# A change to a kernel

A Trainium2 kernel in raw Bass. Each change is traced through the code before it is run; then its result is given, and at the end why.

## The inputs

The reference program's inputs, by name, type and shape:

~~~text
x: float32 [4, 256, 256]
ctx_1024: float32 [4, 256, 128]
fside_BxSx2_0: float32 [4, 256, 2]
g_xattn: float32 [1]
g_ffn: float32 [1]
L0_xattn_Wq: float32 [256, 256]
L0_xattn_Wkv: float32 [128, 512]
L0_xattn_Wout: float32 [256, 256]
L0_xattn_bout: float32 [256]
L0_ffn_router_weight: float32 [64, 256]
L0_ffn_gate_up_proj: float32 [64, 256, 192]
L0_ffn_down_proj: float32 [64, 96, 256]
~~~

## The kernel

This version passes the check below. Parts that the changes do not touch are left out, as marked.

~~~python
from contextlib import ExitStack
import concourse.bass as bass
from concourse import mybir
P = 128
F32 = mybir.dt.float32
BF16 = mybir.dt.bfloat16
U32 = mybir.dt.uint32
I32 = mybir.dt.int32
ALU = mybir.AluOpType
ACT = mybir.ActivationFunctionType
AX = mybir.AxisListType
PARTS = 64
PROD = 48
MAXROWS = 50
VCOLS = 32
LAG = 3
DEN = 8
ACCS = 4
FINAL = 8
RING = 16
CHUNK = 2
TOPK = 8
TWO_PI = 6.283185307179586
PI_F = 3.1415925
MAGIC = 12582912.0
def need(eng, sem, value):
    if isinstance(value, int) and value <= 0:
        return
    eng.wait_ge(sem, value)
def hold(eng, sem, value):
    eng.wait_ge(sem, value)
    eng.nop(nofuse=True)
class Links:
    def __init__(self, eng, sem, base):
        self.eng, self.sem, self.base, self.n = eng, sem, base, 0
    def link(self, ins):
        self.n += 1
        ins.then_inc(self.sem, 1)
        hold(self.eng, self.sem, self.base + self.n)
def two_part(v):
    hi = float(int(v * 256)) / 256
    return hi, v - hi
def flamingo(nc, x, ctx_1024, fside_BxSx2_0, g_xattn, g_ffn, L0_xattn_Wq, L0_xattn_Wkv, L0_xattn_Wout,
             L0_xattn_bout, L0_ffn_router_weight, L0_ffn_gate_up_proj, L0_ffn_down_proj, out):
    B, N, D = x.shape
    CD = ctx_1024.shape[2]
    HD = 8
    H = D // HD
    T = B * N
    NT = T // P
    TB = N // P
    G = H // 4
    E, _, I2 = L0_ffn_gate_up_proj.shape
    I = I2 // 2
    C = P
    DC = D // P
    ROW = D + E + 4
    ID = D + E
    ITEMS = B * G
    SCALE = float(HD) ** -0.5
    NSC = TB * TOPK
    HALF = HD // 4
    LATE = E // 4
    ROUND_IN = 16 * RING // CHUNK
    assert LATE == RING and E == 4 * RING
    assert (N, D, CD, H, E, I, TB, G, DC, HALF) == (256, 256, 128, 32, 64, 96, 2, 8, 2, 2)
    xf = x.rearrange("b n d -> (b n) d").rearrange("(t p) d -> p t d", p=P)
    of = out.rearrange("b n d -> (b n) d").rearrange("(t p) d -> p t d", p=P)
    ctxf = ctx_1024.rearrange("b n d -> (b n) d").rearrange("(t p) d -> p t d", p=P)
    posf = fside_BxSx2_0.rearrange("b n d -> (b n) d").rearrange("(t p) d -> p t d", p=P)
    wgu_src = L0_ffn_gate_up_proj.rearrange("e (p c) f -> p e (c f)", c=DC)
    wd_src = L0_ffn_down_proj.rearrange("e i h -> i e h")
    slots = nc.dram_tensor("slots", [E * C, ROW], F32, kind="Internal").ap()
    acc = [nc.dram_tensor(f"acc{a}", [T + P, D], F32, kind="Internal").ap() for a in range(ACCS)]
    with ExitStack() as ctx:
        arena = (nc.sbuf_base + 63) // 64 * 64
        top = [arena]
        def at(name, shape, dt, offset):
            return nc.alloc_sbuf_tensor_at(name, shape, dt, offset=offset)
        def sb(name, shape, dt):
            n = 4 if dt != BF16 else 2
            for s in shape[1:]:
                n *= s
            here = top[0]
            top[0] = (here + n + 31) // 32 * 32
            return at(name, shape, dt, here)
        def sem(name):
            return ctx.enter_context(nc.semaphore(name))
        def psum(name, shape, dt):
            return ctx.enter_context(nc.psum_tensor(name, shape, dt))
# ... lines 91 to 105 left out
        top[0] = end_of_weights
        xall = sb("xall", [P, NT, D], F32)
        identf = sb("identf", [P, P], F32)
        identb = sb("identb", [P, P], BF16)
        before = sb("before", [P, P], BF16)
# ... lines 111 to 113 left out
        slot_i = sb("slot_i", [P, TB * E], I32)
        ids = sb("ids", [P, NT], I32)
        half_neg = sb("half_neg", [P, NT], F32)
        gates = sb("gates", [P, 4], F32)
        wrT = sb("wrT", [P, DC, E], F32)
        stat2 = sb("stat2", [P, TB, 6], F32)
# ... lines 120 to 154 left out
        wout = sb("wout", [P, DC * D], F32)
        pos = sb("pos", [P, NT, 2], F32)
        cosT = sb("cosT", [P, NT, HD], F32)
        sinT = sb("sinT", [P, NT, HD], F32)
        nmax = sb("nmax", [P, 2, TB, 4], F32)
        rden = sb("rden", [P, TB, 4], F32)
        stat1 = sb("stat1", [P, NT, 6], F32)
        mv1 = sb("mv1", [P, NT, 2], F32)
        rstd1 = sb("rstd1", [P, NT], F32)
        end_attn = top[0]
        assert end_attn <= nc.sbuf_usable_end, (end_attn, nc.sbuf_usable_end)
        top[0] = shared
        xe = sb("xe", [P, RING, ROW], F32)
        ye = sb("ye", [P, ACCS, D], F32)
        xeT = sb("xeT", [P, 2, DC * C], F32)
        hsb = sb("hsb", [P, 2, I], F32)
        sg = sb("sg", [P, 2, I], F32)
        hT = sb("hT", [P, 2, C], F32)
        assert top[0] <= nc.sbuf_usable_end
        fin = [at(f"fin{a}", [P, NT, D], F32, arena + a * NT * D * 4) for a in range(ACCS)]
        ctxall = at("ctxall", [P, NT, CD], F32, late - 4 * NT * CD)
        rw = at("rw", [E, D], F32, late - 4 * NT * CD - 4 * D)
        ang_at = late - 4 * NT * CD - 4 * D - 6 * NT * 4 * 4
        ang, turns, red, cosr, over = (at(f"angle{i}", [P, NT, 4], F32, ang_at + i * NT * 4 * 4) for i in range(5))
        zrow = at("zrow", [P, ROW], F32, (ang_at - 4 * ROW) // 32 * 32)
        early = LATE - 8
# ... lines 181 to 193 left out
        wkv_in, wq_in, wout_in = sem("wkv_in"), sem("wq_in"), sem("wout_in")
        wd_in = [sem(f"wd_in{i}") for i in range(4)]
        wgu_in = [sem(f"wgu_in{i}") for i in range(LATE // 8)]
        wgu_late = sem("wgu_late")
        acc_done = [sem(f"acc_done{a}") for a in range(ACCS)]
        slots_filled, acc_filled = sem("slots_filled"), sem("acc_filled")
        consts, zrow_ready = sem("consts"), sem("zrow_ready")
        table_links, sin_done, tables = sem("table_links"), sem("sin_done"), sem("tables")
        rw_T, wrT_ready = sem("rw_T"), sem("wrT_ready")
        stats1, rstd1_ready, gates_ready = sem("stats1"), sem("rstd1_ready"), sem("gates_ready")
        stat_links = sem("stat_links")
        xn_ready, ctxc_ready = sem("xn_ready"), sem("ctxc_ready")
        psx_full, psx_free = sem("psx_full"), sem("psx_free")
        v_staged = sem("v_staged")
        q_rot, k_rot, rope_links = sem("q_rot"), sem("k_rot"), sem("rope_links")
        turn_links = sem("turn_links")
        split_links, split_done = sem("split_links"), sem("split_done")
        pads = sem("pads")
        t1_full, qk_ready = sem("t1_full"), sem("qk_ready")
        s_full, max_done, mhi_done, m_ready = sem("s_full"), sem("max_done"), sem("mhi_done"), sem("m_ready")
        t2_full, qm_ready = sem("t2_full"), sem("qm_ready")
        st_full, exp_done, pv_done = sem("st_full"), sem("exp_done"), sem("pv_done")
        ot_ready, rden_done, v_ready = sem("ot_ready"), sem("rden_done"), sem("v_ready")
        ot_turned, normed, biased = sem("ot_turned"), sem("normed"), sem("biased")
        x1_ready, stats2, rstd2_ready, y_ready = sem("x1_ready"), sem("stats2"), sem("rstd2_ready"), sem("y_ready")
        ln_links, route_links = sem("ln_links"), sem("route_links")
        nbest_ready, expl_ready, chosen_ready, idx_ready = (
            sem("nbest_ready"), sem("expl_ready"), sem("chosen_ready"), sem("idx_ready"))
        wrec_ready = sem("wrec_ready")
        weigh_links, weighed, seen_done = sem("weigh_links"), sem("weighed"), sem("seen_done")
        rows_ready = sem("rows_ready")
        scattered = sem("scattered")
        xe_in = [sem(f"xe_in{i}") for i in range(RING)]
        xeT_full, xeT_ready, gu_full, sg_ready, h_ready = (
            sem("xeT_full"), sem("xeT_ready"), sem("gu_full"), sem("sg_ready"), sem("h_ready"))
        hT_full, hT_ready, y_full, ye_ready = sem("hT_full"), sem("hT_ready"), sem("y_full"), sem("ye_ready")
        fin_in = [sem(f"fin_in{a}") for a in range(ACCS)]
        pool_links = sem("pool_links")
        fin_links, out_ready, out_done = sem("fin_links"), sem("out_ready"), sem("out_done")
        prep = ["ctxT", "xnT", "q", "kv0", "kv1"]
        SLOT = {0: ("ctxT", None, "xnT"), 1: ("q_a", None, "q"), 2: (None, None, "kv0"), 3: ("kv1", "attnT", "wout_a"),
                4: ("wout", None, None), 5: (None, "ynT", "logit"), 6: (None, None, "rank")}
        epi = ["attnT", "wout", "ynT", "logit", "rank"]
        SLOT_LAST = {3: (None, "attnT", "wout_a"), 4: ("wout", None, None), 5: ("ynT", "logit", None), 6: ("rank", None, None)}
        def jobs_of(names, slot):
            return [name for g in range(G) for name in slot.get(g, ()) if name in names]
        FIRST, MIDDLE, LAST, TAIL = jobs_of(prep, SLOT), jobs_of(prep + epi, SLOT), jobs_of(epi, SLOT_LAST), epi
        BASE1 = len(prep) + len(FIRST)
        BASE_LAST = BASE1 + (B - 2) * len(MIDDLE)
        BASE_TAIL = BASE_LAST + len(LAST)
        def use(region, b, name):
            if region == "pro":
                return ["ctxT", "kv0", "kv1", "xnT", "q"].index(name)
            if region == "first":
                return len(prep) + FIRST.index(name)
            if region == "middle":
                return BASE1 + (b - 1) * len(MIDDLE) + MIDDLE.index(name)
            if region == "last":
                return BASE_LAST + LAST.index(name)
            return BASE_TAIL + TAIL.index(name)
        def jobs_at(region, g):
            if region in ("last", "tail"):
                return SLOT_LAST.get(g, (None,) * 3) if region == "last" else (None,) * 3
            has = prep if region == "first" else prep + epi
            return [n if n and n.removesuffix("_a") in has else None for n in SLOT.get(g, (None,) * 3)]
        def item(region, b, g, back):
            if region == "tail" and g >= back:
                return None
            if g >= back:
                return b, g - back
            return None if region == "first" else (b - 1, g - back + G)
        def regions(eng, body):
            body("first", 0)
            with eng.Fori(1, B - 1) as b:
                body("middle", b)
            body("last", B - 1)
        def qm_by_act(region, g):
            return g >= 4 and region != "tail"
        def turn(eng, b, what, one, other, links, n):
            buf, done = (qsb, q_rot) if what == "q" else (ksb, k_rot)
            v = buf[:].rearrange("p (t h d) -> p t h d", t=TB, d=HD)
            pairs = buf[:].rearrange("p (t h f a) -> p t h f a", t=TB, h=H, a=2)
            crossed = other.rearrange("p (t h f a) -> p t h f a", t=TB, h=H, a=2)
            c = cosT[:, bass.ds(b * TB, TB), :].unsqueeze(2).to_broadcast([P, TB, H, HD])
            eng.tensor_tensor(one.rearrange("p (t h d) -> p t h d", t=TB, d=HD), v, c, ALU.mult)
            for o in range(2):
                s = sinT[:, bass.ds(b * TB, TB), o::2].unsqueeze(2).to_broadcast([P, TB, H, HD // 2])
                last = eng.tensor_tensor(crossed[:, :, :, :, o], pairs[:, :, :, :, 1 - o], s, ALU.mult)
            last.then_inc(links, 1)
            hold(eng, links, n)
            eng.tensor_tensor(buf[:], one, other, ALU.add).then_inc(done, 1)
        def acc_of(e):
            return e % ACCS if e < E - FINAL else ACCS - 2 + e % 2
        def additions(a, e):
            return sum(acc_of(x) == a for x in range(e))
        block = ctx.enter_context(nc.Block())
        @block.sync
        def _(sp):
            sp.dma_start(xall[:, 0:TB, :], xf[:, 0:TB, :]).then_inc(x_in, 16)
            sp.dma_start(ctxall[:, 0:TB, :], ctxf[:, 0:TB, :]).then_inc(ctx_in, 16)
            sp.dma_start(pos[:], posf).then_inc(pos_in, 16)
            sp.dma_start(wkv[:], L0_xattn_Wkv).then_inc(wkv_in, 16)
            sp.dma_start(wq[:], L0_xattn_Wq.rearrange("(p c) n -> p (c n)", c=DC)).then_inc(wq_in, 16)
            sp.dma_start(xall[:, TB:NT, :], xf[:, TB:NT, :]).then_inc(x_rest_in, 16)
            sp.dma_start(ctxall[:, TB:NT, :], ctxf[:, TB:NT, :]).then_inc(ctx_rest_in, 16)
            sp.dma_start(rw[:], L0_ffn_router_weight).then_inc(small_in, 16)
            sp.dma_start(gates[:, 0:1], g_xattn.partition_broadcast(P)).then_inc(small_in, 16)
            sp.dma_start(gates[:, 1:2], g_ffn.partition_broadcast(P)).then_inc(small_in, 16)
            sp.dma_start(boutg[:], L0_xattn_bout.partition_broadcast(P)).then_inc(small_in, 16)
            sp.dma_start(wout[:], L0_xattn_Wout.rearrange("(p c) n -> p (c n)", c=DC)).then_inc(wout_in, 16)
            sp.wait_ge(zrow_ready, 1)
            sp.dma_start(slots.rearrange("(e c) r -> c e r", c=C),
                         zrow[:].unsqueeze(1).to_broadcast([P, E, ROW])).then_inc(slots_filled, 16)
            for i in range(4):
                n = E // 4
                sp.dma_start(wd[0:I, i * n:(i + 1) * n, :], wd_src[:, i * n:(i + 1) * n, :]).then_inc(wd_in[i], 16)
            for a in range(ACCS):
                sp.dma_start(acc[a].rearrange("(t p) d -> p t d", p=P),
                             zrow[:, 0:D].unsqueeze(1).to_broadcast([P, NT + 1, D])).then_inc(acc_filled, 16)
            def load_gu(i):
                sp.dma_start(wgu[:, 8 * i:8 * i + 8, :], wgu_src[:, 8 * i:8 * i + 8, :]).then_inc(wgu_in[i], 16)
            for i in range(early // 8):
                load_gu(i)
            sp.wait_ge(ctxc_ready, B)
            sp.wait_ge(wrT_ready, 1)
            sp.wait_ge(sin_done, 1)
            sp.wait_ge(slots_filled, 16)
            sp.wait_ge(acc_filled, 16 * ACCS)
            load_gu(early // 8)
            sp.wait_ge(pv_done, ITEMS)
            sp.wait_ge(qm_ready, ITEMS)
            def load_piece(e):
                sp.dma_start(wgu[:, e:e + CHUNK, :], wgu_src[:, e:e + CHUNK, :]).then_inc(wgu_late, 16)
            sp.wait_ge(scattered, 16 * NSC * (B - 1))
            for e in range(RING, 2 * RING, CHUNK):
                load_piece(e)
            sp.wait_ge(wgu_late, ROUND_IN)
            for e in range(2 * RING, 3 * RING, CHUNK):
                load_piece(e)
            sp.wait_ge(scattered, 16 * NSC * B)
            def load_slots(e, r):
                sp.dma_start(xe[:, r, :], slots[bass.ds(e * C, C), :]).then_inc(xe_in[r], 16)
            for r in range(RING):
                load_slots(r, r)
            def reload(it, r):
                sp.wait_ge(acc_done[r % ACCS], 16 * ((RING // ACCS) * (it - 1) + r // ACCS + 1))
                load_slots(it * RING + r, r)
            sp.wait_ge(wgu_late, 2 * ROUND_IN)
            for r in range(RING):
                if r % CHUNK == 0:
                    load_piece(3 * RING + r)
                reload(1, r)
            with sp.Fori(2, E // RING) as it:
                for r in range(RING):
                    reload(it, r)
            for a in range(ACCS):
                sp.wait_ge(acc_done[a], 16 * additions(a, E))
                for h in range(2):
                    sp.dma_start(fin[a][:, h * 4:h * 4 + 4, :],
                                 acc[a].rearrange("(t p) d -> p t d", p=P)[:, h * 4:h * 4 + 4, :]).then_inc(fin_in[a], 16)
            for h in range(2):
                sp.wait_ge(out_ready, h + 1)
                sp.dma_start(of[:, h * 4:h * 4 + 4, :], xall[:, h * 4:h * 4 + 4, :]).then_inc(out_done, 16)
            sp.wait_ge(out_done, 32)
        @block.tensor
        def _(pe):
            pe.wait_ge(consts, 1)
            def bank_x(region, b, name):
                need(pe, psx_free, use(region, b, name))
            def do(region, b, name):
                name, _, half = name.partition("_")
                bank_x(region, b, name)
                tiles = (0,) if half else (1,) if region not in ("pro", "tail") else range(TB)
                if name == "xnT":
                    pe.wait_ge(xn_ready, TB * (b + 2))
                    for t in range(TB):
                        for c in range(DC):
                            last = pe.transpose(psX[:, (c * TB + t) * P:(c * TB + t + 1) * P], xn[:, t, c::DC], identf[:])
                elif name == "ctxT":
                    pe.wait_ge(ctxc_ready, b + 2)
                    for t in range(TB):
                        last = pe.transpose(psX[:, t * P:(t + 1) * P], ctxc[:, t, :], identf[:])
                elif name == "q":
                    for t in tiles:
                        for c in range(DC):
                            last = pe.matmul(psX[:, t * D:(t + 1) * D], xT[:, c, t * P:(t + 1) * P],
                                             wq[:, c * D:(c + 1) * D], start=(c == 0), stop=(c == DC - 1))
                elif name in ("kv0", "kv1"):
                    t = int(name[2])
                    last = pe.matmul(psX[:, 0:2 * D], ctxT[:, t * P:(t + 1) * P], wkv[:], start=True, stop=True)
                elif name == "attnT":
                    pe.wait_ge(normed, b * G)
                    for t in range(TB):
                        for c in range(DC):
                            last = pe.transpose(psX[:, (c * TB + t) * P:(c * TB + t + 1) * P], attn[:, t, c::DC], identf[:])
                elif name == "wout":
                    for t in tiles:
                        for c in range(DC):
                            last = pe.matmul(psX[:, t * D:(t + 1) * D], attnT[:, c, t * P:(t + 1) * P],
                                             wout[:, c * D:(c + 1) * D], start=(c == 0), stop=(c == DC - 1))
# ... lines 394 to 403 left out
                elif name == "rank":
                    pe.wait_ge(chosen_ready, b)
                    need(pe, seen_done, 2 * (b - 1))
                    pe.matmul(psX[:, 0:E], before[:], chosenb[:, 0, :], start=True, stop=False)
                    pe.matmul(psX[:, 0:E], onesb[:], seen[:], start=False, stop=True)
# ... lines 409 to 413 left out
            def t1(b, g, par):
                if g == 0:
                    pe.wait_ge(split_done, 2 * (b + 1))
                need(pe, qk_ready, b * G + g)
                for src, o in ((qsp, 0), (ksp, 2 * N)):
                    for ct in range(2):
                        for t in range(TB):
                            col = par * (TB * H * PARTS) + t * H * PARTS + (4 * g + 2 * ct) * PARTS
                            last = pe.transpose(psT1[:, o + ct * N + t * P:o + ct * N + (t + 1) * P],
                                                src[:, bass.ds(col, P)], identb[:])
                last.then_inc(t1_full, 1)
            def logits(b, g, j):
                t, ct = j % 2, j // 2
                need(pe, max_done, b * H + 4 * g + j - 1)
                pe.matmul(psS[t][:], qT[:, g % 4, ct * N + t * P:ct * N + (t + 1) * P], kT[:, g % 4, ct, :],
                          start=True, stop=True).then_inc(s_full, 1)
            def t2(b, g, par):
                hold(pe, m_ready, b * G + g + 1)
                for ct in range(2):
                    for t in range(TB):
                        col = par * (TB * H * PARTS) + t * H * PARTS + (4 * g + 2 * ct) * PARTS
                        last = pe.transpose(psT2[:, ct * N + t * P:ct * N + (t + 1) * P],
                                            qsp[:, bass.ds(col, P)], identb[:])
                last.then_inc(t2_full, 1)
            def shifted(b, g, j):
                h, ct = j % 2, j // 2
                if j == 0:
                    pe.wait_ge(qm_ready, b * G + g + 1)
                need(pe, exp_done, b * H + 4 * g + j - 1)
                for kc in range(TB):
                    last = pe.matmul(psST[h][:, kc * N:(kc + 1) * N],
                                     kT[:, g % 4, ct, h * N + kc * P:h * N + (kc + 1) * P],
                                     qm[:, g % 2, ct * N:(ct + 1) * N], start=True, stop=True)
                last.then_inc(st_full, 1)
            def pv(b, g):
                pe.wait_ge(exp_done, b * H + 4 * g + 4)
                need(pe, normed, b * G + g)
                if g == 0:
                    pe.wait_ge(v_ready, b + 1)
                for kc in range(TB):
                    for j in range(4):
                        last = pe.matmul(psO[32 * j:32 * j + 32, 0:N],
                                         vaug[:, kc, (4 * g + j) * VCOLS:(4 * g + j + 1) * VCOLS],
                                         probs[:, g % 2, (2 * j + kc) * N:(2 * j + kc + 1) * N],
                                         start=(kc == 0), stop=(kc == TB - 1))
                last.then_inc(pv_done, 1)
            def ot(b, g):
                pe.wait_ge(ot_ready, b * G + g + 1)
                for t in range(TB):
                    last = pe.transpose(ps_ot[:, t * P:(t + 1) * P], otsb[:, g % 2, t * P:(t + 1) * P], identf[:])
                last.then_inc(ot_turned, 1)
# ... lines 465 to 516 left out
            def batch(region, b):
                for g in range(G):
                    step(region, b, g)
# ... lines 520 to 527 left out
            def to_cols(e, par, r, rounds):
                pe.wait_ge(xe_in[r], 16 * rounds)
                need(pe, xeT_ready, e - 1)
                for c in range(DC):
                    last = pe.transpose(bank_xT[par][:, c * C:(c + 1) * C], xe[:, r, c:D:DC], identf[:])
                last.then_inc(xeT_full, 1)
            def gate_up(e, par):
                pe.wait_ge(xeT_ready, e + 1)
                need(pe, h_ready, e - 1)
                for c in range(DC):
                    last = pe.matmul(bank_gu[par][:, 0:I2], xeT[:, par, c * C:(c + 1) * C],
                                     wgu[:, e, c * I2:(c + 1) * I2], start=(c == 0), stop=(c == DC - 1))
                last.then_inc(gu_full, 1)
            def turn_h(e, par):
                pe.wait_ge(h_ready, e + 1)
                need(pe, hT_ready, e - 1)
                pe.transpose(bank_hT[par][0:I, 0:C], hsb[:, par, :], identf[:]).then_inc(hT_full, 1)
            def down(e, par):
                pe.wait_ge(hT_ready, e + 1)
                need(pe, ye_ready, e - 1)
                pe.matmul(bank_y[par][:, 0:D], hT[0:I, par, :], wd[0:I, e, :], start=True, stop=True).then_inc(y_full, 1)
            def estep(s, k, it=0):
                first, final = isinstance(s, int) and s < 1, isinstance(s, int) and s > E - 3
                if not final:
                    e = s + 2
                    to_cols(e, k % 2, (k + 2) % RING, it + (k + 2) // RING + 1)
                if not (isinstance(s, int) and (s + 1 < 0 or s + 1 >= E)):
                    gate_up(s + 1, (k + 1) % 2)
                if not (isinstance(s, int) and (s < 0 or s >= E)):
                    turn_h(s, k % 2)
                if not first:
                    down(s - 1, (k + 1) % 2)
            LOOPS = (E - 5) // RING
# ... lines 561 to 569 left out
        def _(act):
            def take_ctx(b):
                act.copy(ctxc[:], ctxall[:, bass.ds(b * TB, TB), :]).then_inc(ctxc_ready, 1)
            def do(region, b, name):
                if name in (None, "q_a", "wout_a", "wout", "logit", "rank"):
                    return
                act.wait_ge(psx_full, use(region, b, name) + 1)
                if name in ("xnT", "ynT"):
# ... lines 578 to 591 left out
            def evac_qk(n, slot):
                act.wait_ge(t1_full, n + 1)
                act.copy(qT[:, slot, :], psT1[:, 0:2 * N])
                for h in range(2):
                    last = act.copy(kT[64 * h:64 * h + 64, slot, :, h * N:(h + 1) * N],
                                    psT1[64 * h:64 * h + 64, 2 * N:4 * N].rearrange("p (c n) -> p c n", c=2))
                last.then_inc(qk_ready, 1)
            def expo(b, g, j):
                act.wait_ge(st_full, b * H + 4 * g + j + 1)
                if j == 0:
                    need(act, pv_done, b * G + g - 1)
                act.activation(probs[:, g % 2, j * 2 * N:(j + 1) * 2 * N], psST[j % 2][:], ACT.Exp,
                               scale=SCALE).then_inc(exp_done, 1)
            def evac_qm(b, g):
                act.wait_ge(t2_full, b * G + g + 1)
                act.copy(qm[:, g % 2, :], psT2[:, 0:2 * N]).then_inc(qm_ready, 1)
            def evac_ot(b, g):
                act.wait_ge(pv_done, b * G + g + 1)
                act.copy(otsb[:, g % 2, :], psO[:, 0:N]).then_inc(ot_ready, 1)
            def copy_v(b):
                act.wait_ge(v_staged, TB * (b + 1))
                act.copy(vaug[:].rearrange("p t (h c) -> p (t h) c", c=VCOLS)[:, :, 0:HD],
                         vstage[:].rearrange("p t (h d) -> p (t h) d", d=HD)).then_inc(v_ready, 1)
            def weights_of(b):
                act.wait_ge(nbest_ready, b)
                need(act, weighed, b - 1)
                for t in range(TB):
                    act.activation(exp8[:, t, :], best[:, t, :], ACT.Exp, bias=nbest[:, t:t + 1],
                                   accum_out=wsum[:, t:t + 1])
                    last = act.activation(expl[:, t, :], logit[:, t, :], ACT.Exp, bias=nbest[:, t:t + 1])
                last.then_inc(expl_ready, 1)
# ... lines 623 to 662 left out
            act.wait_ge(small_in, 64)
            act.activation(gates[:, 2:4], gates[:, 0:2], ACT.Tanh).then_inc(gates_ready, 1)
            act.wait_ge(ctx_rest_in, 16)
            evac_qk(0, 0)
            def batch(region, b):
                for g in range(G):
                    step(region, b, g)
# ... lines 670 to 675 left out
            def silu(e, par):
                act.wait_ge(gu_full, e + 1)
                need(act, h_ready, e - 1)
                act.activation(sg[:, par, :], bank_gu[par][:, 0:I], ACT.Silu).then_inc(sg_ready, 1)
            def weigh(e, r, rounds):
                act.wait_ge(y_full, e + 1)
                if isinstance(e, int) and e >= ACCS:
                    act.wait_ge(acc_done[acc_of(e - ACCS)], 16 * additions(acc_of(e - ACCS), e - ACCS + 1))
                else:
                    need(act, acc_done[r % ACCS], 16 * ((RING // ACCS) * rounds + r // ACCS))
                act.activation(ye[:, r % ACCS, :], bank_y[r % 2][:, 0:D], ACT.Copy,
                               scale=xe[:, r, bass.ds(D + e, 1)]).then_inc(ye_ready, 1)
# ... lines 688 to 702 left out
        def _(dve):
            LS = Links(dve, stat_links, 0)
            def statistics(tiles):
                for t in tiles:
                    last = dve.bn_stats(stat1[:, t, :], xall[:, t, :])
                LS.link(last)
                for t in tiles:
                    last = dve.bn_aggr(mv1[:, t, :], stat1[:, t, :])
                last.then_inc(stats1, 1)
            dve.wait_ge(x_in, 16)
            statistics(range(TB))
            LT = Links(dve, table_links, 0)
# ... lines 715 to 728 left out
            LT.link(dve.tensor_scalar(cosr[:], cosr[:], PI_F, -PI_F, ALU.min, ALU.max))
            dve.tensor_scalar(red[:], red[:], PI_F, -PI_F, ALU.min, ALU.max).then_inc(tables, 1)
            def normalise(b, t):
                dve.tensor_scalar(xn[:, t, :], xall[:, bass.ds(b * TB + t, 1), :].rearrange("p a d -> p (a d)"),
                                  mv1[:, bass.ds(b * TB + t, 1), 0], rstd1[:, bass.ds(b * TB + t, 1)],
                                  ALU.subtract, ALU.mult).then_inc(xn_ready, 1)
            SPLIT_LINKS = 6
            def split(b, what, part):
# ... lines 737 to 742 left out
                def spread(ap, k):
                    return ap.unsqueeze(2).to_broadcast([P, n, k, HD])
                if part == 0:
                    dve.wait_ge(q_rot if what == "q" else k_rot, b + 1)
                    if what == "q":
                        dve.tensor_copy(to[:, :, PROD // HD, 0:2], zeros[:].unsqueeze(1).to_broadcast([P, n, 2]))
# ... lines 749 to 758 left out
                elif part == 2:
                    dve.tensor_copy(to[:, :, 3:5, :] if what == "q" else to[:, :, 1:4:2, :],
                                    spread(r, 2)).then_inc(split_links, 1)
                else:
                    dve.tensor_tensor(to[:, :, 5 if what == "q" else 2, :], r, to[:, :, 3, :],
                                      ALU.subtract).then_inc(split_done, 1)
            def row_max(b, g, j):
                dve.wait_ge(s_full, b * H + 4 * g + j + 1)
                if j == 0:
                    need(dve, m_ready, b * G + g - 1)
                t, ct = j % 2, j // 2
                dve.tensor_reduce(nmax[:, g % 2, t, 2 * ct:2 * ct + 2], psS[t][:].rearrange("p (h k) -> p h k", h=2), AX.X, ALU.max,
                                  negate=True).then_inc(max_done, 1)
            def store_max(b, g, part):
                size = TB * H * PARTS
                to = qsp[:, bass.ds((b % 2) * size, size)].rearrange("p (t h r) -> p t h r", t=TB, r=PARTS)
                to = to[:, :, 4 * g:4 * g + 4, :]
                if part == 0:
                    dve.wait_ge(max_done, b * H + 4 * g + 4)
                    dve.tensor_copy(to[:, :, :, PROD], nmax[:, g % 2]).then_inc(mhi_done, 1)
                else:
                    dve.wait_ge(mhi_done, b * G + g + 1)
                    dve.tensor_tensor(to[:, :, :, PROD + 1], nmax[:, g % 2], to[:, :, :, PROD],
                                      ALU.subtract).then_inc(m_ready, 1)
            def norm(b, g):
                o = ps_ot.rearrange("p (t j c) -> p t j c", t=TB, j=4)
                dve.wait_ge(ot_turned, b * G + g + 1)
                dve.reciprocal(rden[:], o[:, :, :, DEN]).then_inc(rden_done, 1)
                dve.wait_ge(rden_done, b * G + g + 1)
                dve.tensor_tensor(attn[:, :, g * 32:(g + 1) * 32].rearrange("p t (j d) -> p t j d", d=HD),
                                  o[:, :, :, 0:HD], rden[:].unsqueeze(3).to_broadcast([P, TB, 4, HD]),
                                  ALU.mult).then_inc(normed, 1)
            def evac_qm(b, g):
                dve.wait_ge(t2_full, b * G + g + 1)
                dve.tensor_copy(qm[:, g % 2, :], psT2[:, 0:2 * N]).then_inc(qm_ready, 1)
            LN_LINKS, ROUTE_LINKS = 2, 6
            def residual(region, b, part):
                n = use(region, b, "wout")
                mine = xall[:, bass.ds((b - 1) * TB, TB), :]
                if part == 0:
                    dve.wait_ge(biased, b)
                    dve.wait_ge(psx_full, n + 1)
                    dve.scalar_tensor_tensor(mine, psX[:].rearrange("p (t d) -> p t d", t=TB), gates[:, 2:3], mine,
                                             ALU.mult, ALU.add).then_inc(psx_free, 1)
                elif part == 1:
                    hold(dve, psx_free, n + 1)
                    for t in range(TB):
                        last = dve.bn_stats(stat2[:, t, :],
                                            xall[:, bass.ds((b - 1) * TB + t, 1), :].rearrange("p a d -> p (a d)"))
                    last.then_inc(ln_links, 1)
                elif part == 2:
# ... lines 810 to 812 left out
                    last.then_inc(ln_links, 1)
                else:
                    dve.wait_ge(ln_links, (b - 1) * LN_LINKS + 2)
                    dve.tensor_scalar(mv2[:, :, 1], mv2[:, :, 1], 1e-5, None, ALU.add).then_inc(stats2, 1)
            def second_norm(b, t):
                dve.wait_ge(rstd2_ready, b)
                need(dve, scattered, 16 * NSC * (b - 1))
                dve.tensor_scalar(rows[:, t, 0:D], xall[:, bass.ds((b - 1) * TB + t, 1), :].rearrange("p a d -> p (a d)"),
                                  mv2[:, t, 0:1], rstd2[:, t:t + 1], ALU.subtract, ALU.mult).then_inc(y_ready, 1)
            def choose(region, b, part):
                n = use(region, b, "logit")
# ... lines 824 to 827 left out
                elif part == 1:
                    hold(dve, psx_free, n + 1)
                    for t in range(TB):
                        last = dve.max(best[:, t, :], logit[:, t, :])
                    last.then_inc(route_links, 1)
                elif part == 2:
                    dve.wait_ge(route_links, links + 1)
                    dve.tensor_scalar(nbest[:], best[:, :, 0], -1.0, None, ALU.mult).then_inc(nbest_ready, 1)
                    for t in range(TB):
                        last = dve.match_replace(cut[:, t, :], best[:, t, :], logit[:, t, :], -3.0e38)
                    last.then_inc(route_links, 1)
                elif part == 3:
                    dve.wait_ge(route_links, links + 2)
                    need(dve, weighed, b - 1)
                    dve.tensor_tensor(chosen[:], cut[:], logit[:], ALU.not_equal).then_inc(route_links, 1)
                else:
                    dve.wait_ge(route_links, links + 3)
                    need(dve, seen_done, 2 * (b - 1))
                    dve.tensor_copy(chosenb[:], chosen[:]).then_inc(chosen_ready, 1)
            def place_choice(region, b, part):
# ... lines 848 to 850 left out
                if part == 0:
                    dve.wait_ge(psx_full, n + 1)
                    dve.tensor_scalar(drop[:], rank, float(C), 2.0 * E * C, ALU.is_ge, ALU.mult)
                    dve.tensor_tensor(place[:], rank, slot0[:].rearrange("p (t e) -> p t e", t=TB),
                                      ALU.add).then_inc(route_links, 1)
                elif part == 1:
                    dve.wait_ge(route_links, links + 1)
                    dve.tensor_tensor(place[:], place[:], drop[:], ALU.max).then_inc(psx_free, 1)
                elif part == 2:
                    dve.wait_ge(psx_free, n + 1)
                    dve.scalar_tensor_tensor(place[:], place[:], 1.0, chosen[:], ALU.add, ALU.mult).then_inc(route_links, 1)
                elif part == 3:
                    hold(dve, route_links, links + 2)
                    for t in range(TB):
                        last = dve.max(best8[:, t, :], place[:, t, :])
                    last.then_inc(route_links, 1)
                else:
                    dve.wait_ge(route_links, links + 3)
                    dve.tensor_scalar(idx[:], best8[:], 1.0, None, ALU.subtract).then_inc(idx_ready, 1)
            def factor(b):
                need(dve, weighed, b - 1)
                dve.wait_ge(expl_ready, b)
                dve.reciprocal(wrec[:], wsum[:]).then_inc(wrec_ready, 1)
            BESIDE = {0: (["n0"], [], ["n1"], [], []),
# ... lines 875 to 879 left out
            BESIDE_LAST = {4: (["r0"], ["r1"], ["r2"], ["r3"], ["y0", "y1"]),
                           5: ([], [], [], ["c0"], ["c1", "c2", "c3", "c4"]),
                           6: ([], ["p0"], ["p1"], ["p2"], ["p3", "w0", "p4"])}
            def beside(region, b, g, where):
                for name in (BESIDE_LAST if region == "last" else BESIDE).get(g, [[]] * 5)[where]:
                    kind, part = name[0], int(name[1])
                    if region in ("first", "middle"):
# ... lines 887 to 930 left out
            dve.wait_ge(x_rest_in, 16)
            statistics(range(TB, NT))
            dve.wait_ge(sin_done, 1)
            dve.wait_ge(psx_free, use("pro", -1, "q") + 1)
# ... lines 935 to 942 left out
            def batch(region, b):
                for g in range(G):
                    step(region, b, g)
# ... lines 946 to 949 left out
                residual("tail", B, part)
            for t in range(TB):
                second_norm(B, t)
            for part in range(5):
                choose("tail", B, part)
            factor(B)
            for part in range(5):
                place_choice("tail", B, part)
            def evac_xT(e, par):
                dve.wait_ge(xeT_full, e + 1)
                need(dve, gu_full, e - 1)
                dve.tensor_copy(xeT[:, par, :], bank_xT[par][:, 0:DC * C]).then_inc(xeT_ready, 1)
            def times_up(e, par):
                dve.wait_ge(sg_ready, e + 1)
                need(dve, hT_full, e - 1)
                dve.tensor_tensor(hsb[:, par, :], bank_gu[par][:, I:I2], sg[:, par, :], ALU.mult).then_inc(h_ready, 1)
            def evac_hT(e, par):
                dve.wait_ge(hT_full, e + 1)
                need(dve, y_full, e - 1)
                dve.tensor_copy(hT[0:I, par, :], bank_hT[par][0:I, 0:C]).then_inc(hT_ready, 1)
            def estep(s, k):
                known = isinstance(s, int)
                if not (known and s + 2 >= E):
                    evac_xT(s + 2, k % 2)
                if not (known and (s + 1 < 0 or s + 1 >= E)):
                    times_up(s + 1, (k + 1) % 2)
                if not (known and (s < 0 or s >= E)):
                    evac_hT(s, k % 2)
            for s in range(-2, 3):
                estep(s, s)
            LOOPS = (E - 5) // RING
            with dve.Fori(0, LOOPS) as it:
                for k in range(3, RING + 3):
                    estep(it * RING + k, k)
            for s in range(LOOPS * RING + 3, E + 1):
                estep(s, s)
            L = Links(dve, fin_links, 0)
            for a in range(ACCS):
                dve.wait_ge(fin_in[a], 32)
                for h in range(2):
                    mine = xall[:, 4 * h:4 * h + 4, :]
                    last = dve.scalar_tensor_tensor(mine, fin[a][:, 4 * h:4 * h + 4, :], gates[:, 3:4], mine,
                                                    ALU.mult, ALU.add)
                    if a == ACCS - 1:
                        last.then_inc(out_ready, 1)
                if a < ACCS - 1:
                    L.link(last)
        @block.gpsimd
        def _(pool):
            LP = Links(pool, pool_links, 0)
            LP.link(pool.memset(zrow[:], 0.0))
            pool.iota(zrow[:, ID:ID + 1].bitcast(I32), [[0, 1]], base=T, channel_multiplier=1).then_inc(zrow_ready, 1)
            pool.memset(before[:], 0.0)
            LP.link(pool.memset(identf[:], 0.0))
            LP.link(pool.affine_select(out=identf[:], in_=identf[:], compare_op=ALU.not_equal, fill=1.0, base=0,
                                       pattern=[[-1, P]], channel_multiplier=1))
            pool.tensor_copy(identb[:], identf[:]).then_inc(consts, 1)
            pool.memset(half_neg[:], -0.5)
            pool.memset(zeros[:], 0.0)
            q16 = qsp[:].rearrange("p (n r) -> p n r", r=PARTS)
            k16 = ksp[:].rearrange("p (n r) -> p n r", r=PARTS)
            LP.link(pool.memset(q16[:, :, PROD:PARTS].bitcast(F32), 0.0))
            def root1(tiles, n):
                pool.wait_ge(stats1, n)
                LP.link(pool.tensor_scalar(rstd1[:, tiles], mv1[:, tiles, 1], 1e-5, None, ALU.add))
                pool.tensor_tensor(rstd1[:, tiles], rstd1[:, tiles], half_neg[:, tiles], ALU.pow).then_inc(rstd1_ready, 1)
            root1(slice(0, TB), 1)
            pool.memset(k16[:, :, MAXROWS:PARTS].bitcast(F32), 0.0)
            pool.memset(k16[:, :, PROD:MAXROWS], 1.0)
            pool.memset(kT[:].bitcast(F32), 0.0).then_inc(pads, 1)
            pool.wait_ge(sin_done, 1)
            pool.wait_ge(psx_free, use("pro", -1, "kv1") + 1)
            turn(pool, 0, "k", rt[:], rt2[:], rope_links, 1)
            LP.link(pool.memset(vaug[:], 0.0))
            pool.memset(vaug[:].rearrange("p t (h c) -> p (t h) c", c=VCOLS)[:, :, DEN:DEN + 1], 1.0).then_inc(pads, 1)
            root1(slice(TB, NT), 2)
            pool.affine_select(out=before[:], in_=before[:], compare_op=ALU.is_ge, fill=1.0, base=0,
                               pattern=[[-1, P]], channel_multiplier=1)
            pool.memset(onesb[:], 1.0)
            LP.link(pool.memset(seen[:], 0.0))
            pool.iota(ids[:], [[P, NT]], base=0, channel_multiplier=1)
            LP.link(pool.iota(slot_i[:], [[0, TB], [C, E]], base=0, channel_multiplier=0))
            pool.tensor_copy(slot0[:], slot_i[:])
            pool.memset(rows[:, :, ID:ROW], 0.0).then_inc(rows_ready, 1)
            def rotate(region, b, what):
                if what == "k":
                    pool.wait_ge(q_rot, b + 2)
                else:
                    need(pool, k_rot, b + 1)
                hold(pool, psx_free, use(region, b, "q" if what == "q" else "kv1") + 1)
                if what == "q":
                    hold(pool, split_done, 2 * b + 2)
                turn(pool, b + 1, what, rt[:], rt2[:], rope_links, 2 * b + (2 if what == "q" else 3))
            def root(b):
                pool.wait_ge(stats2, b)
                pool.tensor_tensor(rstd2[:], mv2[:, :, 1], half_neg[:, 0:TB], ALU.pow).then_inc(rstd2_ready, 1)
            def scatter(region, b):
                need(pool, scattered, 16 * NSC * (b - 1))
                hold(pool, rows_ready, b)
                pool.tensor_copy(rows[:, :, ID].bitcast(I32), ids[:, bass.ds((b - 1) * TB, TB)]).then_inc(rows_ready, 1)
                pool.wait_ge(chosen_ready, b)
                pool.wait_ge(expl_ready, b)
                pool.tensor_tensor(wbuf[:], expl[:], chosen[:], ALU.mult).then_inc(weigh_links, 1)
                pool.wait_ge(wrec_ready, b)
                hold(pool, weigh_links, b)
                pool.tensor_tensor(rows[:, :, D:ID], wbuf[:], wrec[:].unsqueeze(2).to_broadcast([P, TB, E]),
                                   ALU.mult).then_inc(weighed, 1)
                hold(pool, psx_full, use(region, b, "rank") + 1)
                pool.tensor_tensor(seen[:], seen[:], chosenb[:, 0, :], ALU.add).then_inc(seen_done, 1)
                hold(pool, seen_done, 2 * b - 1)
                pool.tensor_tensor(seen[:], seen[:], chosenb[:, 1, :], ALU.add).then_inc(seen_done, 1)
                pool.wait_ge(weighed, b)
                pool.wait_ge(rows_ready, b + 1)
# ... lines 1063 to 1068 left out
            def bias(b):
                hold(pool, xn_ready, TB * (b + 1))
                mine = xall[:, bass.ds(b * TB, TB), :]
                pool.tensor_tensor(mine, mine, boutg[:].unsqueeze(1).to_broadcast([P, TB, D]), ALU.add).then_inc(biased, 1)
            pool.wait_ge(gates_ready, 1)
            LP.link(pool.tensor_scalar(boutg[:], boutg[:], gates[:, 2:3], None, ALU.mult))
            bias(0)
            def batch(region, b):
                if region != "last":
                    rotate(region, b, "q")
                    rotate(region, b, "k")
                    bias(b + 1)
                if region != "first":
                    root(b)
                    scatter(region, b)
                else:
                    pool.wait_ge(slots_filled, 16)
            regions(pool, batch)
            root(B)
            scatter("tail", B)
            def add_rows(e, r, rounds):
                a = acc_of(e) if isinstance(e, int) else r % ACCS
                pool.wait_ge(ye_ready, e + 1)
                hold(pool, acc_done[a], 16 * (additions(a, e) if isinstance(e, int) else
                                              (RING // ACCS) * rounds + r // ACCS))
                pool.indirect_dma_start(out=acc[a],
                                        out_offset=bass.IndirectOffsetOnAxis(ap=xe[:, r, ID:ID + 1].bitcast(U32), axis=0),
                                        in_=ye[:, r % ACCS, :], in_offset=None, bounds_check=T + P - 1, oob_is_err=True,
                                        compute_op=ALU.add).then_inc(acc_done[a], 16)
            pool.wait_ge(acc_filled, 16 * ACCS)
            with pool.Fori(0, E // RING - 1) as it:
                for r in range(RING):
# ... lines 1101 to 1103 left out
_INS = ["x", "ctx_1024", "fside_BxSx2_0", "g_xattn", "g_ffn", "L0_xattn_Wq", "L0_xattn_Wkv", "L0_xattn_Wout",
        "L0_xattn_bout", "L0_ffn_router_weight", "L0_ffn_gate_up_proj", "L0_ffn_down_proj"]
def kernel(**inputs):
# ... lines 1107 to 1112 left out
    for name in _INS:
        a = _np.ascontiguousarray(inputs[name])
        arrays[f"in_{name}"] = a
        args.append(nc.dram_tensor(f"in_{name}", a.shape, _mybir.dt.from_np(a.dtype), kind="ExternalInput").ap())
    shape = inputs["x"].shape
    out = nc.dram_tensor("out_0", shape, _mybir.dt.float32, kind="ExternalOutput").ap()
    flamingo(nc, *args, out)
    r = _run(nc, [arrays], core_ids=[0])
    return r.results[0]["out_0"]
~~~

## The check

Each version is built for the chip and then run in the instruction-level simulator with its race detector on. The run must end, and the outputs must be finite and agree with the reference within bounds. A version can fail by a data race, a semaphore race, a deadlock, NaN or inf, wrong values, a read of memory that it has not written, or a refusal by the build. The simulator fills memory that was never written with NaN and refuses most reads of bytes that still belong to an earlier tile. The race detector takes semaphore waits and drains, with what follows from them, as order. Queue order serves between TensorE's matmuls and transposes, except in the row-tile case below; on another engine it does not order a compute instruction's write after an earlier compute instruction's read, whatever the distance. It also counts as data races, when nothing orders them, two engines on one PSUM bank and 32-partition quadrant, reads included; two matmuls from different row tiles of one tiling mode into one bank and quadrant; and two Pool instructions in which different Q7 cores both read or both write the same 16 partitions, the cores being counted from each operand's start partition. A wait on an engine's compute instruction covers its earlier compute instructions. Most reads of SBUF or PSUM bytes last written under another tensor's name are refused, padding included.

## Change 1, to the kernel above

~~~diff
--- before.py
+++ after.py
@@ -16,7 +16,7 @@
 LAG = 3
 DEN = 8
 ACCS = 4
-FINAL = 8
+FINAL = 7
 RING = 16
 CHUNK = 2
 TOPK = 8
@@ -283,9 +283,10 @@
             hold(eng, links, n)
             eng.tensor_tensor(buf[:], one, other, ALU.add).then_inc(done, 1)
         def acc_of(e):
-            return e % ACCS if e < E - FINAL else ACCS - 2 + e % 2
+            return e % ACCS if e < E - FINAL else 1 + (e - E + FINAL) % (ACCS - 1)
         def additions(a, e):
             return sum(acc_of(x) == a for x in range(e))
+        by_end = sorted(range(ACCS), key=lambda a: max(e for e in range(E) if acc_of(e) == a))
         block = ctx.enter_context(nc.Block())
         @block.sync
         def _(sp):
@@ -346,15 +347,15 @@
             with sp.Fori(2, E // RING) as it:
                 for r in range(RING):
                     reload(it, r)
-            for a in range(ACCS):
+            for a in by_end:
                 sp.wait_ge(acc_done[a], 16 * additions(a, E))
-                for h in range(2):
-                    sp.dma_start(fin[a][:, h * 4:h * 4 + 4, :],
-                                 acc[a].rearrange("(t p) d -> p t d", p=P)[:, h * 4:h * 4 + 4, :]).then_inc(fin_in[a], 16)
-            for h in range(2):
-                sp.wait_ge(out_ready, h + 1)
-                sp.dma_start(of[:, h * 4:h * 4 + 4, :], xall[:, h * 4:h * 4 + 4, :]).then_inc(out_done, 16)
-            sp.wait_ge(out_done, 32)
+                for b in range(B):
+                    sp.dma_start(fin[a][:, b * TB:(b + 1) * TB, :],
+                                 acc[a].rearrange("(t p) d -> p t d", p=P)[:, b * TB:(b + 1) * TB, :]).then_inc(fin_in[a], 16)
+            for b in range(B):
+                sp.wait_ge(out_ready, b + 1)
+                sp.dma_start(of[:, b * TB:(b + 1) * TB, :], xall[:, b * TB:(b + 1) * TB, :]).then_inc(out_done, 16)
+            sp.wait_ge(out_done, 16 * B)
         @block.tensor
         def _(pe):
             pe.wait_ge(consts, 1)
@@ -983,17 +984,15 @@
                     estep(it * RING + k, k)
             for s in range(LOOPS * RING + 3, E + 1):
                 estep(s, s)
-            L = Links(dve, fin_links, 0)
-            for a in range(ACCS):
-                dve.wait_ge(fin_in[a], 32)
-                for h in range(2):
-                    mine = xall[:, 4 * h:4 * h + 4, :]
-                    last = dve.scalar_tensor_tensor(mine, fin[a][:, 4 * h:4 * h + 4, :], gates[:, 3:4], mine,
-                                                    ALU.mult, ALU.add)
-                    if a == ACCS - 1:
-                        last.then_inc(out_ready, 1)
-                if a < ACCS - 1:
-                    L.link(last)
+            for n, a in enumerate(by_end):
+                last_one = n == ACCS - 1
+                for some in (slice(b * TB, (b + 1) * TB) for b in range(B)) if last_one else (slice(0, NT),):
+                    dve.wait_ge(fin_in[a], 16 * (some.stop // TB))
+                    if n:
+                        dve.wait_ge(fin_links, n)
+                    mine = xall[:, some, :]
+                    dve.scalar_tensor_tensor(mine, fin[a][:, some, :], gates[:, 3:4], mine, ALU.mult,
+                                             ALU.add).then_inc(out_ready if last_one else fin_links, 1)
         @block.gpsimd
         def _(pool):
             LP = Links(pool, pool_links, 0)
~~~

### Trace

1. The hunks in order, with sizes from the assert (N=256, TB=2) and `xall[:, 4:8]`: NT=8, B=4, E=64.
 - `FINAL` goes from 8 to 7.
 - `acc_of` spreads the last experts over accumulators 1 to 3. `by_end` is a new Python list.
 - SP tail: the loop runs in `by_end` order, with four two-tile loads per accumulator into `fin[a]` on `fin_in[a]`, four stores on `out_done`, and waits on `out_ready` 1 to 4.
 - DVE tail: one whole-tile `scalar_tensor_tensor` for each of the first three accumulators on `fin_links`; for the last one, four per-batch instructions on `out_ready`. `Links` and its nop go away.

2. `acc_of` by hand. For e below 57 it is e % 4. Then 57→1, 58→2, 59→3, 60→1, 61→2, 62→3, 63→1. Totals: acc0 15 (e=0..56), acc1 14+3=17, acc2 14+2=16, acc3 14+2=16, together 64. Last users are 56, 63, 61 and 62, so `by_end` is [0, 2, 3, 1]. It is evaluated on Python ints and E is defined earlier.

3. Do the loop formulas that assume e % 4 reach the changed range? `reload(it, r)` waits for expert (it-1)*16+r on `acc_done[r % ACCS]`; its largest is 47, below 57. The Pool loop `pool.Fori(0, E // RING - 1)` covers e=0..47. Later integer experts use `additions(a, e)`: for e=57, a=1, it holds 16*14, met by e=53; for e=63, 16*16, met by e=60. Each accumulator keeps one add in flight, which agrees with the Trainium skill's DMA page on waiting before an accumulating DMA meets another access to the same bytes.

4. Is a `ye` slot overwritten while an add still reads it? `weigh` with an integer e waits for `acc_of(e - ACCS)` at `additions(..., e - ACCS + 1)`. For e=61 that is expert 57, acc1, 15 additions; for e=63 it is expert 59, acc3, 15 additions. Slot e % 4 was last used by e-4, so the wait names the right DMA. The symbolic branch is safe while e is below 57; the ACT loop body calling it is left out, but the PE and DVE loops with LOOPS=3 end at s=50.

5. Do early `fin` loads overwrite live weights? `fin` covers 32 KiB from `arena`. The allocation lines for the weights are left out. Loads of `fin[0]` start after expert 56, `fin[2]` after 61, `fin[3]` after 62, `fin[1]` after 63. At 1536 bytes per expert for `wgu` (DC*I2 fp32) 32 KiB is about 22 experts, and at 1024 bytes for `wd` it is 32 experts. If either tensor begins the arena, those experts finished long before and the chain `y_full`→`ye_ready`→`acc_done` orders it. Nothing printed gives a conflict.

6. DRAM reads: `sp.wait_ge(acc_done[a], 16 * additions(a, E))` waits 240, 256, 256 and 272 for accumulators 0, 2, 3 and 1, the full totals of step 2, before the loads of each. The slices 0:2, 2:4, 4:6 and 6:8 tile both `fin[a]` and `xall`, with the extra acc tile 8 left out as before. Every byte of `fin[a]` is written under its own name.

7. DVE chain on `xall`. n=0, a=0 waits `fin_in[0]` ≥ 64, since `some.stop // TB` = 8//2 = 4; all four loads are covered. It raises `fin_links` to 1. n=1 waits 1, n=2 waits 2, and each of the four last instructions waits 3. The removed nop: does its loss unorder the read-after-write? The wait stands directly before the instruction on the same queue, so the producer's completion is required. The operands are SBUF fp32 with a `[P,1]` gate, as before.

8. Stores: the last four instructions raise `out_ready` 1, 2, 3, 4 in DVE order, and SP stores slice b after b+1. DVE is strict FIFO and a wait covers earlier instructions. `sp.wait_ge(out_done, 16 * B)` waits 64 for four stores, which is the whole sum.

9. Now the last accumulator, a=1. SP issues four DMAs back to back, each `.then_inc(fin_in[a], 16)`, with no wait between them. DVE does `dve.wait_ge(fin_in[a], 16 * (some.stop // TB))` for stops 2, 4, 6, 8, so 16, 32, 48, 64. Can 16 be reached without the first load having landed? The four loads share one semaphore that starts at 0. Per the DMA page of the Trainium skill, each DMA's count is made of increments from engines that finish independently, and two in-flight DMAs on one semaphore let a wait for 16·(k+1) pass before DMA k has landed, because later ones fill the count. Eight increments from load 0 and eight from load 1 satisfy the first wait. Nor does one issuing queue give FIFO completion.

10. Does some other wait order the loads before DVE reads `fin[1][:, 0:2, :]`? `fin_links` ≥ 3 concerns accumulators 0, 2 and 3 only. SP waits on `out_ready` only after issuing all four. So waits 16, 32 and 48 are each open to different increments; 64 is exact. The former code waited only for 32 after two loads, the complete sum, and it had no partial value.

11. The printed code elsewhere avoids this: `sp.wait_ge(wgu_late, ROUND_IN)` stands between rounds of pieces, `wgu_in` and `wd_in` are lists with one semaphore per load, and `x_in` and `x_rest_in` are separate. The new partial waits have no such separation.

12. Weighing: counts, accumulators and the DVE chain close; no cycle appears, since every awaited total is issued. The fault is the partial wait on `fin_in[1]`, present on every schedule as a wait that different increments can meet. A data race on `fin[1]` is its consequence, but the ambiguous semaphore comes first. In a simulator that treats a queue's loads as landing in order it could escape, which looks unlikely. The forecast is a semaphore race.

Verdict before the run: it fails with a semaphore race (chance of passing: 9 in 100).

### Result

The version failed with a semaphore race.

~~~text
SemaphoreRace: DVE (I-5579) waits for semaphore $204 fin_in1 >= 16, which can be met by SP (I-446) (incremented it to 16) and also by SP (I-449) (incremented it to 64): on hardware the wait may pass after either.
~~~

## Trying a fix

Step 9 found this fault: `fin_in1` is the last accumulator's semaphore, and its wait for 16 can be met by SP I-446 or I-449, loads without an order between them. Each slice needs its own semaphore; one wait for 64 would give up the per-batch finish.

~~~diff
--- before.py
+++ after.py
@@ -229,4 +229,5 @@
         hT_full, hT_ready, y_full, ye_ready = sem("hT_full"), sem("hT_ready"), sem("y_full"), sem("ye_ready")
         fin_in = [sem(f"fin_in{a}") for a in range(ACCS)]
+        fin_last = [sem(f"fin_last{b}") for b in range(B)]
         pool_links = sem("pool_links")
         fin_links, out_ready, out_done = sem("fin_links"), sem("out_ready"), sem("out_done")
@@ -352,5 +353,6 @@
                 for b in range(B):
                     sp.dma_start(fin[a][:, b * TB:(b + 1) * TB, :],
-                                 acc[a].rearrange("(t p) d -> p t d", p=P)[:, b * TB:(b + 1) * TB, :]).then_inc(fin_in[a], 16)
+                                 acc[a].rearrange("(t p) d -> p t d", p=P)[:, b * TB:(b + 1) * TB, :]).then_inc(
+                                     fin_last[b] if a == by_end[-1] else fin_in[a], 16)
             for b in range(B):
                 sp.wait_ge(out_ready, b + 1)
@@ -988,5 +990,8 @@
                 last_one = n == ACCS - 1
                 for some in (slice(b * TB, (b + 1) * TB) for b in range(B)) if last_one else (slice(0, NT),):
-                    dve.wait_ge(fin_in[a], 16 * (some.stop // TB))
+                    if last_one:
+                        dve.wait_ge(fin_last[some.start // TB], 16)
+                    else:
+                        dve.wait_ge(fin_in[a], 16 * B)
                     if n:
                         dve.wait_ge(fin_links, n)
~~~

Each `fin_last[b]` receives one DMA's 16, so its wait names exactly the load of slice b. The first three accumulators still wait for 64, the whole sum of four loads. Four more semaphores are taken; `fin_in1` is number 204 and few are declared after it, so 256 should likely suffice. A fault hidden behind the first, in the left-out ACT or Pool lines for the last experts, is the remaining risk. Chance of passing: 88 in 100.

The patched version passed the check.

The pass confirms that a semaphore per slice removes the ambiguous wait, and that four more semaphores fit; it was not run on a chip. The patch cures the fault and keeps the per-batch finish: each slice of the last accumulator is still added after its own load. Separate semaphores were not strictly needed: a wait on SP for each load before it issued the next would also have ordered the increments. It leaves `fin_in[by_end[-1]]` declared but unused, which could be dropped. The accumulator split and the new order were not tested alone.

## Why change 1 failed

A wait on a counter that several unordered DMAs raise is exact only at their full sum. The passing kernel issued two loads per accumulator and waited for 32, that full sum, so no partial value of `fin_in` was awaited.

A chip could meet the fault too: the Trainium skill's DMA page says such a wait can pass before the earlier load has fully landed, and reports stale data from it on trn2. This kernel was not run on a chip.

The trace in hindsight. Steps 9 and 10 decided it, and both hold: the partial waits are open to different increments, and neither `fin_links` nor `out_ready` orders the loads. Step 11 rightly set the separate semaphores elsewhere against them.

Recounting gives accumulator totals of 15, 17, 16 and 16, sums of 240, 272, 256 and 256, and `by_end` = [0, 2, 3, 1], as steps 2 and 6 have them.

Step 5 rested on left-out weight allocations and step 4 on the unprinted ACT loop; the patched version leaves those parts as they were in the changed version, and its run met no complaint there. The message settles step 12's doubt: the check does not take a queue's loads as landing in order.

To carry over. When a single full wait on a DMA semaphore is split into partial waits, check that every DMA which a partial wait does not count is ordered after that wait, or after the landing of the DMAs which it counts. Otherwise put a wait between the parts, or give each part its own semaphore.
